# A change to a kernel

A Trainium2 kernel in raw Bass. Each change is traced through the code before it is run; then its result is given, and at the end why.

## The inputs

From the reference program:

~~~python
kernel_name = 'mk_vit_tower_cls_d1_tok_img512_r4_086c2f'
~~~

The reference program's inputs, by name, type and shape:

~~~text
x: float32 [64, 2, 104, 104]
cls_tok: float32 [1, 1, 128]
L0_tok_gamma: float32 [10, 104, 104]
L0_tok_beta: float32 [10, 104, 104]
L0_tok_W: float32 [128, 10, 8, 8]
L0_tok_b: float32 [128]
L0_attn_Wq: float32 [128, 128]
L0_attn_Wk: float32 [128, 128]
L0_attn_Wv: float32 [128, 128]
L0_attn_memory0: float32 [128, 128]
L0_ffn_W: float32 [7, 160, 160]
L0_ffn_b: float32 [7, 160]
~~~

## The kernel

This version passes the check below. Parts that the changes do not touch are left out, as marked.

~~~python
from contextlib import ExitStack
import concourse.bass as bass
from concourse import mybir
F32 = mybir.dt.float32
BF16 = mybir.dt.bfloat16
ALU = mybir.AluOpType
ACT = mybir.ActivationFunctionType
AX = mybir.AxisListType
P = 128
B = 64
E = 128
S = 104
HALF = 4
N = S // (2 * HALF)
PATCHES = N * N
SHIFTS = 5
LR = 0.01
LN_EPS = 1e-5
TOK_EPS = 1e-7
PIXELS = 2 * SHIFTS * S * S
TILES = N
TOKENS = 2 * N
BODIES = N // 2
GROUPS = [range(0, 4), range(4, 7), range(7, 10), range(10, 13)]
TAIL_GROUPS = [range(0, 4), range(4, 7)]
NG = len(GROUPS)
HALF_TILE = N // 2
CLS = TILES - 1
THIRD = [0, 1, 2, 0, 1, 2, 0, 1, 2, 0, 1, 2, 1]
STAT_CHUNKS = [(0, 28), (28, 24), (52, 24), (76, 16), (92, 12)]
STATS = [(0, 4, "mid", 3), (100, 4, "mid", 3), (0, 4, "edge", 2), (100, 4, "edge", 2),
         (4, 48, "edge", 3), (52, 48, "edge", 3)] + [(4 * q, 4, "mid", 5) for q in range(1, 25)]
VECTOR_SHIFTS = {0: [0, 1], 1: [2], 2: [0, 1, 2]}
POOL_SHIFTS = {0: [3], 1: [4], 2: [3, 4]}
PARTS = 3
TERM_ROWS = PARTS * PARTS * 4
SMALLS = 16 * 6
def fixed(r, value):
    return isinstance(r, int) and r == value
def tower(nc, x_rows, x_win, gamma, beta, weight, bias, cls_tok, wq, wk, wv_t, mem_t, ident, same_image, out, parked):
    with ExitStack() as ctx:
        def sb(name, shape, dtype=F32):
            return ctx.enter_context(nc.sbuf_tensor(name, shape, dtype))
        def pb(name):
            return ctx.enter_context(nc.psum_tensor(name, [P, 512], F32))
        def sem(name):
            return ctx.enter_context(nc.semaphore(name))
# ... lines 48 to 52 left out
        wt = sb("wt", [P, SHIFTS, E])
        scaled = sb("scaled", [P, SHIFTS, TOKENS, B])
        terms = sb("terms", [TERM_ROWS, PATCHES // 2 + 1, E], BF16)
# ... lines 56 to 58 left out
        scale_rows = sb("scale_rows", [TERM_ROWS, P], BF16)
# ... lines 60 to 76 left out
        moments = sb("moments", [P, 6])
# ... lines 78 to 84 left out
        result = sb("result", [P, TILES, E])
# ... lines 86 to 95 left out
        conv_ps = [pb("conv0"), pb("conv1")]
# ... lines 97 to 99 left out
        out_ps = [pb("out0"), pb("out1"), pb("out2")]
        images_in = [sem(f"images_in{i}") for i in range(len(STAT_CHUNKS))]
        patch_in = [sem("patch_in_even"), sem("patch_in_odd")]
        first_offsets_in = sem("first_offsets_in")
        offset_in = [sem("offset_in_even"), sem("offset_in_odd")]
# ... lines 105 to 131 left out
        scale_parts_ready = sem("scale_parts_ready")
        scale_rows_ready = sem("scale_rows_ready")
        scaled_vector = sem("scaled_vector")
        scaled_pool = sem("scaled_pool")
        last_pad = sem("last_pad")
        conv_done = sem("conv_done")
        h_ready = sem("h_ready")
        cls_stats_ready = sem("cls_stats_ready")
        mv_ready = sem("mv_ready")
        ln1_var_ready = sem("ln1_var_ready")
        ln1_rstd_ready = sem("ln1_rstd_ready")
        x_hat_ready = sem("x_hat_ready")
        turned = sem("turned")
# ... lines 145 to 150 left out
        h2_ready = sem("h2_ready")
# ... lines 152 to 154 left out
        ln2_rstd_ready = sem("ln2_rstd_ready")
        ln2_affine_ready = sem("ln2_affine_ready")
        result_ready = sem("result_ready")
        def group_no(r, n):
            return NG * r + (n + 1)
        def tile_no(r, k):
            return TILES * r + (k + 1)
        def token_no(r, k, half):
            return TOKENS * r + (2 * k + half + 1)
        def tiles_of(r, n):
            return (TAIL_GROUPS if fixed(r, BODIES) else GROUPS)[n]
        def rows_of(r, k):
            return B if fixed(r, BODIES) and k == HALF_TILE else P
        def parts(r, n):
            tiles = tiles_of(r, n)
            if rows_of(r, tiles[-1]) == B:
                return [(tiles[0], len(tiles) - 1, P), (tiles[-1], 1, B)]
            return [(tiles[0], len(tiles), P)]
        def scaled_rows(r, k):
            return 2 * r + (1 if 2 * k + 1 < N or rows_of(r, k) == B else 2)
        def next_group(r, n, ahead):
            n += ahead
            if n >= NG and not fixed(r, BODIES):
                r, n = r + 1, n - NG
            return None if fixed(r, BODIES) and n >= len(TAIL_GROUPS) else (r, n)
        block = ctx.enter_context(nc.Block())
        @block.sync
        def _(sp):
            def load_patch_row(i, slot):
                sp.dma_start(patch_rows[:, slot], x_win[:, i]).then_inc(patch_in[slot], 16)
            def load_offset_row(i, slot, landed, upper=True, lower=True):
                for a in range(2):
                    if (upper, lower)[a]:
                        for b in range(2):
                            q, src = 32 * (2 * a + b), 32 * (2 * (1 - a) + (1 - b))
                            sp.dma_start(offset_rows[q:q + 32, slot, 1 - b:1 - b + N],
                                         x_win[src:src + 32, i - 1 + a]).then_inc(landed, 16)
            def store(r, n):
                for half in range(2):
                    for k0, count, rows in parts(r, n):
                        if rows == P or not half:
                            sp.dma_start(out[:, bass.ds(token_no(r, k0, half), count, 2)],
                                         result[half * B:half * B + B, k0:k0 + count]).then_inc(stored[n], 16)
            sp.dma_start(gam[:], gamma).then_inc(gamma_in, 16)
            load_patch_row(0, 0)
            sp.wait_ge(pads_ready, 1)
            load_offset_row(0, 0, first_offsets_in, upper=False)
            load_offset_row(1, 1, first_offsets_in)
            sp.dma_start(wt[:], weight).then_inc(tables_in, 16)
            sp.dma_start(bet[:], beta).then_inc(tables_in, 16)
            load_offset_row(2, 2, offset_in[0])
            load_patch_row(1, 1)
            for i, (row, rows) in enumerate(STAT_CHUNKS):
                sp.dma_start(images[:, row:row + rows], x_rows[:, row:row + rows]).then_inc(images_in[i], 16)
            for blk in range(2):
                sp.wait_ge(term_parts_ready, blk + 1)
                count = P if blk == 0 else PATCHES - P
                sp.dma_start(parked[:, blk * P:blk * P + count].rearrange("k p e -> p k e"),
                             term_parts[0:count, blk].rearrange("p a k e -> p (a k) e")).then_inc(terms_parked, 16)
            sp.wait_ge(consts_ready, 1)
            sp.wait_ge(terms_parked, 32)
            for i in range(2 * PARTS):
                half, row = i // PARTS, 2 * PARTS * i
                m = (PATCHES + 1 - half) // 2
                sp.dma_start(terms[row:row + 2 * PARTS, 0:m], parked[:, half:PATCHES:2]).then_inc(terms_in, 16)
            load_offset_row(3, 3, offset_in[1])
            def body(r, patch_count=2, offsets=((True, True), (True, True))):
                for half in range(len(offsets)):
                    sp.wait_ge(offset_in[half], 64 * (r + 1))
                sp.wait_ge(scaled_vector, 2 * r + 2)
                sp.wait_ge(scaled_pool, 2 * r + 2)
                for half in range(patch_count):
                    load_patch_row(2 * r + (2 + half), half)
                for half, (upper, lower) in enumerate(offsets):
                    load_offset_row(2 * r + (4 + half), 2 * (r & 1) + half, offset_in[half], upper, lower)
                if fixed(r, 0):
                    sp.wait_ge(result_ready, 1)
                    sp.dma_start(out[:, 0], result[0:B, CLS]).then_inc(stored[NG - 1], 16)
                else:
                    sp.wait_ge(result_ready, group_no(r - 1, NG - 1) + 1)
                    store(r - 1, NG - 1)
                for n in range(NG - 1):
                    sp.wait_ge(result_ready, group_no(r, n) + 1)
                    store(r, n)
            body(0)
            with sp.Fori(1, BODIES - 2) as r:
                body(r)
            body(BODIES - 2, 2, ((True, True), (True, False)))
            body(BODIES - 1, 1, ())
            for r, n in ((BODIES - 1, NG - 1), (BODIES, 0), (BODIES, 1)):
                sp.wait_ge(result_ready, group_no(r, n) + 1)
                store(r, n)
            for n in range(NG):
                sp.wait_ge(stored[n], 32 * BODIES + (32, 48, 0, 16)[n])
        @block.tensor
        def _(pe):
            def conv(r, n, a, b):
                tiles, ps = tiles_of(r, n), conv_ps[n % 2]
                for i in range(a, min(b, SHIFTS * len(tiles))):
                    k, s = tiles[i // SHIFTS], i % SHIFTS
                    at, rows = (k - tiles[0]) * E, rows_of(r, k)
                    if s == 0:
                        pe.wait_ge(scaled_vector, scaled_rows(r, k))
                        pe.wait_ge(scaled_pool, scaled_rows(r, k))
                    pe.matmul(ps[0:rows, at:at + E], scaled[:, s, 2 * k:2 * k + rows // B], wt[:, s],
                              start=(i == 0), stop=False, skip_group_check=True)
                if b > SHIFTS * len(tiles):
                    for k0, count, rows in parts(r, n):
                        at = (k0 - tiles[0]) * E
                        last = pe.matmul(ps[0:rows, at:at + count * E], scale_rows[:, 0:rows],
                                         terms[:, bass.ds(TILES * r + k0, count)],
                                         start=False, stop=True, skip_group_check=True)
                    last.then_inc(conv_done, 1)
            def turn(r, n):
                pe.wait_ge(x_hat_ready, group_no(r, n) + 1)
                pe.wait_ge(x_hat_t_ready, group_no(r, n))
                tiles = tiles_of(r, n)
                for k in tiles:
                    at, rows = (k - tiles[0]) * P, rows_of(r, k)
                    last = pe.transpose(turn_ps[:, at:at + rows], x_hat[0:rows, k], ident_sb[0:rows, 0:rows])
                last.then_inc(turned, 1)
            def values(r, n, k):
                pe.wait_ge(x_hat_t_ready, group_no(r, n) + 1)
                pe.wait_ge(vr_ready, tile_no(r, k))
                rows = rows_of(r, k)
                pe.matmul(vr_ps[0:rows, 0:2 * E], x_hat_t[:, k, 0:rows], w_vr[:], start=True,
                          stop=True).then_inc(vr_done, 1)
            def update(r, k, half):
                base = half * B
                pe.wait_ge(vr_ready, tile_no(r, k) + 1)
                pe.wait_ge(state_ready, token_no(r, k, half))
                pe.matmul(state_ps[:, 0:E], vr[base:base + B, THIRD[k], E:2 * E],
                          vr[base:base + B, THIRD[k], 0:E], start=False, stop=False,
                          skip_group_check=True).then_inc(state_done, 1)
            def read(r, k, half):
                base = half * B
                pe.wait_ge(state_ready, token_no(r, k, half) + 1)
                if half == 0 and k > 0:
                    pe.wait_ge(h2_ready, tile_no(r, k) - 1)
                last = pe.matmul(out_ps[THIRD[k]][base:base + B, 0:E], x_hat_t[:, k, base:base + B],
                                 state[:, half], start=True, stop=True)
                if half == 1 or rows_of(r, k) == B:
                    last.then_inc(out_done, 1)
            def step(r, n):
                tiles = tiles_of(r, n)
                ahead, after = next_group(r, n, 2), next_group(r, n, 1)
                total = SHIFTS * len(tiles_of(*ahead)) + 1 if ahead else 0
                def conv_share(j):
                    if ahead:
                        if j == 0:
                            pe.wait_ge(h_ready, group_no(*ahead) - 2)
                        conv(*ahead, total * j // (2 * len(tiles)), total * (j + 1) // (2 * len(tiles)))
                for i, k in enumerate(tiles):
                    update(r, k, 0)
                    if after and k == tiles[-1]:
                        turn(*after)
                    conv_share(2 * i)
                    if k != tiles[-1]:
                        values(r, n, k + 1)
                    read(r, k, 0)
                    if rows_of(r, k) == P:
                        update(r, k, 1)
                        if after and k == tiles[-1]:
                            values(*after, tiles_of(*after)[0])
                        conv_share(2 * i + 1)
                        read(r, k, 1)
# ... lines 321 to 335 left out
            pe.wait_ge(small_in, SMALLS)
            pe.matmul(vr_ps[:, 0:E], wk_sb[:], wq_sb[:], start=True, stop=True).then_inc(product_done, 1)
            pe.matmul(state_ps[:, 0:E], wq_sb[:], mem_sb[:], start=True, stop=False, skip_group_check=True)
            pe.wait_ge(x_hat_ready, 1)
            pe.transpose(turn_ps[:, 0:B], x_hat[0:B, CLS], ident_sb[0:B, 0:B]).then_inc(turned, 1)
            pe.wait_ge(x_hat_t_ready, 1)
            pe.wait_ge(w_vr_ready, 2)
            pe.matmul(vr_ps[0:B, 0:2 * E], x_hat_t[:, CLS, 0:B], w_vr[:], start=True,
                      stop=True).then_inc(vr_done, 1)
            conv(0, 0, 0, SHIFTS * len(GROUPS[0]))
            pe.wait_ge(vr_ready, 1)
            pe.matmul(state_ps[:, 0:E], vr[0:B, THIRD[CLS], E:2 * E], vr[0:B, THIRD[CLS], 0:E], start=False,
                      stop=False, skip_group_check=True).then_inc(state_done, 1)
            pe.wait_ge(state_ready, 1)
            pe.wait_ge(term_rows_ready, 2)
            pe.matmul(out_ps[THIRD[CLS]][0:B, 0:E], x_hat_t[:, CLS, 0:B], state[:, 1], start=True,
                      stop=True).then_inc(out_done, 1)
            conv(0, 1, 0, SHIFTS * len(GROUPS[1]))
            pe.wait_ge(sums_ready, 2)
            pe.matmul(out_ps[2][:, 0:2], same_sb[:], sums[:], start=True, stop=True).then_inc(image_sums_done, 1)
            pe.wait_ge(scale_parts_ready, 3)
            pe.wait_ge(ident_bf_ready, 1)
            pe.matmul(out_ps[2][0:TERM_ROWS, 128:256], scale_parts[:].rearrange("p h a b k -> p (h a b k)"),
                      ident_bf[:], start=True, stop=True).then_inc(scales_done, 1)
            pe.wait_ge(scale_rows_ready, 1)
            pe.wait_ge(terms_in, 16 * 2 * PARTS)
            for n in range(2):
                conv(0, n, SHIFTS * len(GROUPS[n]), SHIFTS * len(GROUPS[n]) + 1)
            turn(0, 0)
            values(0, 0, 0)
            with pe.Fori(0, BODIES - 1) as r:
                for n in range(NG):
                    step(r, n)
            for n in range(NG):
                step(BODIES - 1, n)
            for n in range(len(TAIL_GROUPS)):
                step(BODIES, n)
        @block.scalar
        def _(act):
            def rows_out(r, n):
                act.wait_ge(conv_done, group_no(r, n))
                first = tiles_of(r, n)[0]
                for k0, count, rows in parts(r, n):
                    at = (k0 - first) * E
                    last = act.activation(h[0:rows, k0:k0 + count], conv_ps[n % 2][0:rows, at:at + count * E],
                                          ACT.Identity, scale=moments[0:rows, 5:6])
                last.then_inc(h_ready, 1)
            def turn_out(r, n):
                act.wait_ge(turned, group_no(r, n) + 1)
                first = tiles_of(r, n)[0]
                for k0, count, rows in parts(r, n):
                    at = (k0 - first) * P
                    last = act.copy(x_hat_t[:, k0:k0 + count, 0:rows],
                                    turn_ps[:, at:at + (count - 1) * P + rows])
                last.then_inc(x_hat_t_ready, 1)
            def values_out(r, k):
                rows = rows_of(r, k)
                act.wait_ge(vr_done, tile_no(r, k) + 1)
                act.copy(vr[0:rows, THIRD[k]], vr_ps[0:rows, 0:2 * E]).then_inc(vr_ready, 1)
            def state_out(r, k, half):
                act.wait_ge(state_done, token_no(r, k, half) + 1)
                act.copy(state[:, half], state_ps[:, 0:E]).then_inc(state_ready, 1)
            def step(r, n):
                tiles = tiles_of(r, n)
                ahead, after = next_group(r, n, 2), next_group(r, n, 1)
                for k in tiles:
                    state_out(r, k, 0)
                    if k != tiles[-1]:
                        values_out(r, k + 1)
                    elif after:
                        turn_out(*after)
                    if rows_of(r, k) == P:
                        state_out(r, k, 1)
                        if after and k == tiles[-1]:
                            values_out(after[0], tiles_of(*after)[0])
                if ahead:
                    rows_out(*ahead)
            act.dma_start(h[0:B, CLS], cls_tok.partition_broadcast(B)).then_inc(cls_in, 16)
            for tile, src in ((wq_sb, wq), (wk_sb, wk), (wv_sb, wv_t), (mem_sb, mem_t), (ident_sb, ident),
                              (same_sb, same_image)):
                act.dma_start(tile[:], src).then_inc(small_in, 16)
            act.wait_ge(bias_zero, 1)
            act.dma_start(bias_row[0:1, :], bias).then_inc(bias_in, 16)
            act.wait_ge(small_in, SMALLS)
            act.mul(w_vr[:, 0:E], wv_sb[:], LR).then_inc(w_vr_ready, 1)
            for blk in range(2):
                count = P if blk == 0 else PATCHES - P
                act.wait_ge(terms_done, blk + 1)
                act.copy(term_rows[0:count, blk],
                         out_ps[blk][0:count, 0:2 * E]).then_inc(term_rows_ready, 1)
            act.copy(ident_bf[:], ident_sb[:]).then_inc(ident_bf_ready, 1)
            act.wait_ge(product_done, 1)
            act.copy(w_vr[:, E:2 * E], vr_ps[:, 0:E]).then_inc(w_vr_ready, 1)
            act.wait_ge(turned, 1)
            act.copy(x_hat_t[:, CLS, 0:B], turn_ps[:, 0:B]).then_inc(x_hat_t_ready, 1)
            act.wait_ge(vr_done, 1)
            act.copy(vr[0:B, THIRD[CLS]], vr_ps[0:B, 0:2 * E]).then_inc(vr_ready, 1)
            act.wait_ge(state_done, 1)
            act.copy(state[:, 1], state_ps[:, 0:E]).then_inc(state_ready, 1)
            act.wait_ge(scales_done, 1)
            act.copy(scale_rows[:], out_ps[2][0:TERM_ROWS, 128:256]).then_inc(scale_rows_ready, 1)
            rows_out(0, 0)
            rows_out(0, 1)
            turn_out(0, 0)
            values_out(0, 0)
            with act.Fori(0, BODIES - 1) as r:
                for n in range(NG):
                    step(r, n)
            for n in range(NG):
                step(BODIES - 1, n)
            for n in range(len(TAIL_GROUPS)):
                step(BODIES, n)
        def scale_shift(eng, s, i, parity):
            if s == 0:
                windows = patch_rows[:, parity]
            else:
                slot, right = (i + (1 if s < 3 else 0)) & 3, (s - 1) % 2
                windows = offset_rows[:, slot, right:right + N]
            gains = gam[:, s, bass.ds(i * N, N)].unsqueeze(2).to_broadcast([P, N, B])
            return eng.tensor_tensor(scaled[:, s, parity * N:parity * N + N], windows, gains, ALU.mult)
        def scale_part(eng, shares, done, r, n, j, of):
            parity = 0 if n < 2 else 1
            if n not in shares or fixed(r, BODIES) or (fixed(r, BODIES - 1) and parity):
                return
            mine = shares[n]
            part = mine[len(mine) * j // of:len(mine) * (j + 1) // of]
            if not part:
                return
            if part[0] == mine[0] and n != 1:
                last_row = fixed(r, BODIES - 1)
                eng.wait_ge(patch_in[parity], 16 * (r + 2))
                eng.wait_ge(offset_in[0], 64 * (r + (1 + parity)))
                eng.wait_ge(offset_in[1], 64 * (r + 1) - (32 if last_row else 0))
                if last_row:
                    eng.wait_ge(last_pad, 1)
                eng.wait_ge(conv_done, group_no(r, 3 if parity else 1))
            for s in part:
                last = scale_shift(eng, s, 2 * r + (2 + parity), parity)
            if n != 0 and part[-1] == mine[-1]:
                last.then_inc(done, 1)
        def before(r, n):
            if fixed(r, 0) and n == 0:
                return -1, 3, [CLS], None
            r0, n0 = (r, n - 1) if n else (r - 1, NG - 1)
            if n0 == NG - 1:
                return r0, n0, tiles_of(r0, n0), (stored[n0], 32 * r0 + 16)
            return r0, n0, tiles_of(r0, n0), None if fixed(r0, 0) else (stored[n0], 32 * r0)
        @block.vector
        def _(dve):
            def ln1_stats_of(r, n):
                dve.wait_ge(h_ready, group_no(r, n))
                for k in tiles_of(r, n):
                    rows = rows_of(r, k)
                    last = dve.bn_stats(ln1_stats[0:rows, k], h[0:rows, k])
                return last
            def ln1_moments(r, n):
                for k in tiles_of(r, n):
                    rows = rows_of(r, k)
                    last = dve.bn_aggr(ln1_mv[0:rows, k], ln1_stats[0:rows, k])
                return last
            def ln1_add_eps(r, n):
                a, z = tiles_of(r, n)[0], tiles_of(r, n)[-1] + 1
                dve.tensor_scalar(ln1_var[:, a:z], ln1_mv[:, a:z, 1], LN_EPS, None, ALU.add).then_inc(ln1_var_ready, 1)
            def normalise(r, n):
                dve.wait_ge(ln1_rstd_ready, group_no(r, n) + 1)
                for k in tiles_of(r, n):
                    rows = rows_of(r, k)
                    last = dve.tensor_scalar(x_hat[0:rows, k], h[0:rows, k], ln1_mv[0:rows, k, 0:1],
                                             ln1_rstd[0:rows, k:k + 1], ALU.subtract, ALU.mult)
                last.then_inc(x_hat_ready, 1)
            def add_out(r, n, k):
                rows = rows_of(r, k)
                dve.wait_ge(out_done, tile_no(r, k) + 1)
                dve.tensor_tensor(h2[0:rows, k], out_ps[THIRD[k]][0:rows, 0:E], h[0:rows, k],
                                  ALU.add).then_inc(h2_ready, 1)
                dve.wait_ge(h2_ready, tile_no(r, k) + 1)
                last = dve.bn_stats(ln2_stats[0:rows, k], h2[0:rows, k])
                if fixed(r, BODIES) and k == HALF_TILE:
                    last.then_inc(last_stats_ready, 1)
            def ln2_moments(r, n, tiles, _):
                for k in tiles:
                    rows = B if fixed(r, -1) else rows_of(r, k)
                    last = dve.bn_aggr(ln2_mv[0:rows, k], ln2_stats[0:rows, k])
                return last
            def ln2_add_eps(r, n, tiles, _):
                a, z, rows = tiles[0], tiles[-1] + 1, B if fixed(r, -1) else P
                dve.tensor_scalar(ln2_var[0:rows, a:z], ln2_mv[0:rows, a:z, 1], LN_EPS, None,
                                  ALU.add).then_inc(ln2_var_ready, 1)
            def ln2_result(r, n, tiles, slots_free):
                group, rows = group_no(r, n), B if fixed(r, -1) else P
# ... lines 526 to 528 left out
                dve.scalar_tensor_tensor(ln2_shift[0:rows, a:z], ln2_mv[0:rows, a:z, 0], -1.0,
                                         ln2_rstd[0:rows, a:z], ALU.mult, ALU.mult).then_inc(ln2_affine_ready, 1)
                dve.wait_ge(ln2_affine_ready, group + 1)
                if slots_free:
# ... lines 533 to 537 left out
                last.then_inc(result_ready, 1)
            def step(r, n):
                tiles, after, prev = tiles_of(r, n), next_group(r, n, 1), before(r, n)
                if after:
                    ln1_stats_of(*after)
                scale_part(dve, VECTOR_SHIFTS, scaled_vector, r, n, 0, 3)
                add_out(r, n, tiles[0])
                if after:
                    ln1_moments(*after)
                ln2_moments(*prev).then_inc(mv_ready, 1)
                dve.wait_ge(mv_ready, group_no(r, n) + 2)
                if after:
                    ln1_add_eps(*after)
                ln2_add_eps(*prev)
                scale_part(dve, VECTOR_SHIFTS, scaled_vector, r, n, 1, 3)
                if after:
                    normalise(*after)
                add_out(r, n, tiles[1])
                scale_part(dve, VECTOR_SHIFTS, scaled_vector, r, n, 2, 3)
                ln2_result(*prev)
                for k in tiles[2:]:
                    add_out(r, n, k)
# ... lines 560 to 568 left out
            dve.tensor_scalar(ln1_var[0:B, CLS:CLS + 1], ln1_mv[0:B, CLS, 1:2], LN_EPS, None,
                              ALU.add).then_inc(ln1_var_ready, 1)
            dve.wait_ge(gamma_in, 16)
            dve.wait_ge(patch_in[0], 16)
            dve.wait_ge(first_offsets_in, 16 * 6)
            for s in range(3):
                last = scale_shift(dve, s, 0, 0)
            last.then_inc(scaled_vector, 1)
            dve.wait_ge(ln1_rstd_ready, 1)
            dve.tensor_scalar(x_hat[0:B, CLS], h[0:B, CLS], ln1_mv[0:B, CLS, 0:1],
                              ln1_rstd[0:B, CLS:CLS + 1], ALU.subtract, ALU.mult).then_inc(x_hat_ready, 1)
            dve.wait_ge(patch_in[1], 16)
            dve.wait_ge(offset_in[0], 64)
            for s in range(3):
                last = scale_shift(dve, s, 1, 1)
            last.then_inc(scaled_vector, 1)
            for i, (row, rows) in enumerate(STAT_CHUNKS):
                dve.wait_ge(images_in[i], 16)
# ... lines 587 to 597 left out
            dve.tensor_tensor(stat_tmp[:, 0], stats[:, :, 1], stat_w[:, 0], ALU.mult)
            dve.tensor_tensor(stat_tmp[:, 2], stats[:, :, 2], stat_w[:, 1], ALU.mult).then_inc(stats_step, 1)
            dve.wait_ge(stats_step, 2)
            dve.tensor_reduce(sums[:, 0:1], stat_tmp[:, 0], AX.X, ALU.add).then_inc(sums_ready, 1)
            dve.tensor_tensor(stat_tmp[:, 1], stat_tmp[:, 0], stats[:, :, 1], ALU.mult).then_inc(stats_step, 1)
            dve.wait_ge(stats_step, 3)
            dve.tensor_tensor(stat_tmp[:, 0], stat_tmp[:, 1], stat_tmp[:, 2], ALU.add).then_inc(stats_step, 1)
            dve.wait_ge(stats_step, 4)
            dve.tensor_reduce(sums[:, 1:2], stat_tmp[:, 0], AX.X, ALU.add).then_inc(sums_ready, 1)
            dve.wait_ge(image_sums_done, 1)
            dve.tensor_scalar(moments[:, 0:2], out_ps[2][:, 0:2], 1.0 / PIXELS, None, ALU.mult).then_inc(stats_step, 1)
            dve.wait_ge(stats_step, 5)
            dve.tensor_tensor(moments[:, 2:3], moments[:, 0:1], moments[:, 0:1], ALU.mult).then_inc(stats_step, 1)
            dve.wait_ge(stats_step, 6)
            dve.scalar_tensor_tensor(moments[:, 3:4], moments[:, 1:2], TOK_EPS, moments[:, 2:3], ALU.add,
                                     ALU.subtract).then_inc(image_var_ready, 1)
            dve.wait_ge(cols_zero, 1)
            for half in range(2):
                a = half * B
                dve.tensor_scalar(scale_cols[a:a + B, half, 1:2], moments[a:a + B, 0:1], -1.0, None,
                                  ALU.mult).then_inc(cols_ready, 1)
            dve.wait_ge(image_scale_ready, 1)
            for half in range(2):
                a = half * B
                dve.tensor_copy(scale_cols[a:a + B, half, 0:1], moments[a:a + B, 4:5]).then_inc(cols_ready, 1)
            def once_each(cols):
                return cols.unsqueeze(2).to_broadcast([P, 2, PARTS, 2])
# ... lines 625 to 632 left out
                              ALU.subtract).then_inc(scale_parts_ready, 1)
            dve.wait_ge(out_done, 1)
            dve.tensor_tensor(h2[0:B, CLS], out_ps[THIRD[CLS]][0:B, 0:E], h[0:B, CLS],
                              ALU.add).then_inc(h2_ready, 1)
            dve.wait_ge(h2_ready, 1)
            dve.bn_stats(ln2_stats[0:B, CLS], h2[0:B, CLS])
            ln1_stats_of(0, 0).then_inc(first_stats_ready, 1)
            dve.wait_ge(first_stats_ready, 1)
            ln1_moments(0, 0).then_inc(mv_ready, 1)
            dve.wait_ge(mv_ready, 2)
            ln1_add_eps(0, 0)
            normalise(0, 0)
            for n in range(NG):
                step(0, n)
            with dve.Fori(1, BODIES - 1) as r:
                for n in range(NG):
                    step(r, n)
            for n in range(NG):
                step(BODIES - 1, n)
            for n in range(len(TAIL_GROUPS)):
                step(BODIES, n)
            prev = before(BODIES, len(TAIL_GROUPS))
            dve.wait_ge(last_stats_ready, 1)
            ln2_moments(*prev).then_inc(mv_ready, 1)
            dve.wait_ge(mv_ready, group_no(BODIES, len(TAIL_GROUPS)) + 2)
            ln2_add_eps(*prev)
            ln2_result(*prev)
        @block.gpsimd
        def _(pool):
            def ln1_power(r, n):
                a, z = tiles_of(r, n)[0], tiles_of(r, n)[-1] + 1
                pool.wait_ge(ln1_var_ready, group_no(r, n) + 1)
                pool.tensor_tensor(ln1_rstd[:, a:z], ln1_var[:, a:z], powers[:, 1:1 + z - a],
                                   ALU.pow).then_inc(ln1_rstd_ready, 1)
            def ln2_power(r, n, tiles, _):
                a, z, rows = tiles[0], tiles[-1] + 1, B if fixed(r, -1) else P
                pool.wait_ge(ln2_var_ready, group_no(r, n) + 1)
                pool.tensor_tensor(ln2_rstd[0:rows, a:z], ln2_var[0:rows, a:z], powers[0:rows, 1:1 + z - a],
                                   ALU.pow).then_inc(ln2_rstd_ready, 1)
            def step(r, n):
                after = next_group(r, n, 1)
                scale_part(pool, POOL_SHIFTS, scaled_pool, r, n, 0, 2)
                if after:
                    ln1_power(*after)
                ln2_power(*before(r, n))
                scale_part(pool, POOL_SHIFTS, scaled_pool, r, n, 1, 2)
# ... lines 679 to 695 left out
            for s in (3, 4):
                last = scale_shift(pool, s, 0, 0)
            last.then_inc(scaled_pool, 1)
            pool.wait_ge(offset_in[0], 64)
            for s in (3, 4):
                last = scale_shift(pool, s, 1, 1)
            last.then_inc(scaled_pool, 1)
            for blk in range(2):
                m = P if blk == 0 else PATCHES - P
# ... lines 705 to 707 left out
                pool.wait_ge(term_step, 3 * blk + 1)
                pool.tensor_tensor(rest, term_rows[0:m, blk], parts_of[:, 0], ALU.subtract).then_inc(term_step, 1)
                pool.wait_ge(term_step, 3 * blk + 2)
                pool.tensor_copy(parts_of[:, 1], rest).then_inc(term_step, 1)
                pool.wait_ge(term_step, 3 * blk + 3)
                pool.tensor_tensor(parts_of[:, 2], rest, parts_of[:, 1], ALU.subtract).then_inc(term_parts_ready, 1)
            pool.wait_ge(image_var_ready, 1)
            pool.tensor_tensor(moments[:, 4:6], moments[:, 3:4].to_broadcast([P, 2]), powers[:, 0:2],
                               ALU.pow).then_inc(image_scale_ready, 1)
            ln1_power(0, 0)
            for n in range(NG):
                step(0, n)
            with pool.Fori(1, BODIES - 2) as r:
                for n in range(NG):
                    step(r, n)
            pool.wait_ge(scaled_vector, 2 * (BODIES - 1))
            pool.wait_ge(scaled_pool, 2 * (BODIES - 1))
            pool.wait_ge(ln2_rstd_ready, group_no(BODIES - 3, NG - 2) + 1)
            pool.memset(offset_rows[B:P, 1], 0.0).then_inc(last_pad, 1)
            pool.wait_ge(last_pad, 1)
            for r in (BODIES - 2, BODIES - 1):
                for n in range(NG):
                    step(r, n)
            for n in range(len(TAIL_GROUPS)):
                step(BODIES, n)
            ln2_power(*before(BODIES, len(TAIL_GROUPS)))
def kernel(x, cls_tok, L0_tok_gamma, L0_tok_beta, L0_tok_W, L0_tok_b, L0_attn_Wq, L0_attn_Wk, L0_attn_Wv,
           L0_attn_memory0, L0_ffn_W, L0_ffn_b):
# ... lines 736 to 738 left out
    def windows(a):
        m = a.shape[0]
        a = a.reshape(m, 2, N, 2, HALF, N, 2, HALF)
        return a.transpose(3, 6, 1, 4, 7, 0, 2, 5).reshape(P, m, N, N)
# ... lines 743 to 760 left out
    for name, a in arrays.items():
        in_map[name] = np.ascontiguousarray(a)
        args.append(nc.dram_tensor(name, in_map[name].shape, F32, kind="ExternalInput").ap())
    args.append(nc.dram_tensor("out", (B, PATCHES + 1, E), F32, kind="ExternalOutput").ap())
    args.append(nc.dram_tensor("parked", (2 * PARTS, PATCHES, E), BF16, kind="Internal").ap())
# ... lines 766 to 768 left out
~~~

## The check

Each version is built for the chip and then run in the instruction-level simulator with its race detector on. The run must end, and the outputs must be finite and agree with the reference within bounds. A version can fail by a data race, a semaphore race, a deadlock, NaN or inf, wrong values, a read of memory that it has not written, or a refusal by the build. The simulator fills memory that was never written with NaN and refuses most reads of bytes that still belong to an earlier tile. The race detector takes semaphore waits and drains, with what follows from them, as order. Queue order serves between TensorE's matmuls and transposes, except in the row-tile case below; on another engine it does not order a compute instruction's write after an earlier compute instruction's read, whatever the distance. It also counts as data races, when nothing orders them, two engines on one PSUM bank and 32-partition quadrant, reads included; two matmuls from different row tiles of one tiling mode into one bank and quadrant; and two Pool instructions in which different Q7 cores both read or both write the same 16 partitions, the cores being counted from each operand's start partition. A wait on an engine's compute instruction covers its earlier compute instructions. Most reads of SBUF or PSUM bytes last written under another tensor's name are refused, padding included.

## Change 1, to the kernel above

~~~diff
--- before.py
+++ after.py
@@ -30,8 +30,8 @@
 STAT_CHUNKS = [(0, 28), (28, 24), (52, 24), (76, 16), (92, 12)]
 STATS = [(0, 4, "mid", 3), (100, 4, "mid", 3), (0, 4, "edge", 2), (100, 4, "edge", 2),
          (4, 48, "edge", 3), (52, 48, "edge", 3)] + [(4 * q, 4, "mid", 5) for q in range(1, 25)]
-VECTOR_SHIFTS = {0: [0, 1], 1: [2], 2: [0, 1, 2]}
-POOL_SHIFTS = {0: [3], 1: [4], 2: [3, 4]}
+VECTOR_SHIFTS = {0: [0, 1, 2], 2: [0, 1], 3: [2]}
+POOL_SHIFTS = {0: [3, 4], 2: [3], 3: [4]}
 PARTS = 3
 TERM_ROWS = PARTS * PARTS * 4
 SMALLS = 16 * 6
@@ -135,6 +135,9 @@
         scaled_pool = sem("scaled_pool")
         last_pad = sem("last_pad")
         conv_done = sem("conv_done")
+        raw_ready = sem("raw_ready")
+        first_terms_done = sem("first_terms_done")
+        first_terms_ready = sem("first_terms_ready")
         h_ready = sem("h_ready")
         cls_stats_ready = sem("cls_stats_ready")
         mv_ready = sem("mv_ready")
@@ -211,36 +214,55 @@
                 count = P if blk == 0 else PATCHES - P
                 sp.dma_start(parked[:, blk * P:blk * P + count].rearrange("k p e -> p k e"),
                              term_parts[0:count, blk].rearrange("p a k e -> p (a k) e")).then_inc(terms_parked, 16)
+            load_offset_row(3, 3, offset_in[1])
+            sp.wait_ge(scaled_vector, 1)
+            sp.wait_ge(scaled_pool, 1)
+            load_patch_row(2, 0)
             sp.wait_ge(consts_ready, 1)
             sp.wait_ge(terms_parked, 32)
             for i in range(2 * PARTS):
                 half, row = i // PARTS, 2 * PARTS * i
                 m = (PATCHES + 1 - half) // 2
                 sp.dma_start(terms[row:row + 2 * PARTS, 0:m], parked[:, half:PATCHES:2]).then_inc(terms_in, 16)
-            load_offset_row(3, 3, offset_in[1])
-            def body(r, patch_count=2, offsets=((True, True), (True, True))):
-                for half in range(len(offsets)):
-                    sp.wait_ge(offset_in[half], 64 * (r + 1))
-                sp.wait_ge(scaled_vector, 2 * r + 2)
-                sp.wait_ge(scaled_pool, 2 * r + 2)
-                for half in range(patch_count):
-                    load_patch_row(2 * r + (2 + half), half)
-                for half, (upper, lower) in enumerate(offsets):
-                    load_offset_row(2 * r + (4 + half), 2 * (r & 1) + half, offset_in[half], upper, lower)
+            sp.wait_ge(scaled_vector, 2)
+            sp.wait_ge(scaled_pool, 2)
+            sp.wait_ge(offset_in[0], 64)
+            load_patch_row(3, 1)
+            load_offset_row(4, 0, offset_in[0])
+            sp.wait_ge(offset_in[1], 64)
+            load_offset_row(5, 1, offset_in[1])
+            sp.wait_ge(scaled_vector, 3)
+            sp.wait_ge(scaled_pool, 3)
+            load_patch_row(4, 0)
+            def body(r, loads=True, lower=True):
                 if fixed(r, 0):
                     sp.wait_ge(result_ready, 1)
                     sp.dma_start(out[:, 0], result[0:B, CLS]).then_inc(stored[NG - 1], 16)
                 else:
                     sp.wait_ge(result_ready, group_no(r - 1, NG - 1) + 1)
                     store(r - 1, NG - 1)
+                if loads:
+                    for half in range(2):
+                        sp.wait_ge(offset_in[half], 64 * (r + 2))
+                    sp.wait_ge(scaled_vector, 2 * r + 4)
+                    sp.wait_ge(scaled_pool, 2 * r + 4)
+                    load_patch_row(2 * r + 5, 1)
+                    for half in range(2):
+                        load_offset_row(2 * r + (6 + half), 2 * ((r + 1) & 1) + half, offset_in[half],
+                                        lower=lower or half == 0)
                 for n in range(NG - 1):
                     sp.wait_ge(result_ready, group_no(r, n) + 1)
                     store(r, n)
+                if loads:
+                    sp.wait_ge(scaled_vector, 2 * r + 5)
+                    sp.wait_ge(scaled_pool, 2 * r + 5)
+                    load_patch_row(2 * r + 6, 0)
             body(0)
-            with sp.Fori(1, BODIES - 2) as r:
+            with sp.Fori(1, BODIES - 3) as r:
                 body(r)
-            body(BODIES - 2, 2, ((True, True), (True, False)))
-            body(BODIES - 1, 1, ())
+            body(BODIES - 3, lower=False)
+            body(BODIES - 2, loads=False)
+            body(BODIES - 1, loads=False)
             for r, n in ((BODIES - 1, NG - 1), (BODIES, 0), (BODIES, 1)):
                 sp.wait_ge(result_ready, group_no(r, n) + 1)
                 store(r, n)
@@ -265,6 +287,16 @@
                                          terms[:, bass.ds(TILES * r + k0, count)],
                                          start=False, stop=True, skip_group_check=True)
                     last.then_inc(conv_done, 1)
+            def conv_early(n):
+                tiles = GROUPS[n]
+                for k in tiles:
+                    pe.wait_ge(scaled_vector, scaled_rows(0, k))
+                    pe.wait_ge(scaled_pool, scaled_rows(0, k))
+                    for s in range(SHIFTS):
+                        last = pe.matmul(conv_ps[n][:, (k - tiles[0]) * E:(k - tiles[0]) * E + E],
+                                         scaled[:, s, 2 * k:2 * k + 2], wt[:, s], start=(k == tiles[0] and s == 0),
+                                         stop=(s == SHIFTS - 1), skip_group_check=True)
+                last.then_inc(conv_done, 1)
             def turn(r, n):
                 pe.wait_ge(x_hat_ready, group_no(r, n) + 1)
                 pe.wait_ge(x_hat_t_ready, group_no(r, n))
@@ -297,7 +329,7 @@
                     last.then_inc(out_done, 1)
             def step(r, n):
                 tiles = tiles_of(r, n)
-                ahead, after = next_group(r, n, 2), next_group(r, n, 1)
+                ahead, after = next_group(r, n, NG), next_group(r, n, 1)
                 total = SHIFTS * len(tiles_of(*ahead)) + 1 if ahead else 0
                 def conv_share(j):
                     if ahead:
@@ -342,7 +374,7 @@
             pe.wait_ge(w_vr_ready, 2)
             pe.matmul(vr_ps[0:B, 0:2 * E], x_hat_t[:, CLS, 0:B], w_vr[:], start=True,
                       stop=True).then_inc(vr_done, 1)
-            conv(0, 0, 0, SHIFTS * len(GROUPS[0]))
+            conv_early(0)
             pe.wait_ge(vr_ready, 1)
             pe.matmul(state_ps[:, 0:E], vr[0:B, THIRD[CLS], E:2 * E], vr[0:B, THIRD[CLS], 0:E], start=False,
                       stop=False, skip_group_check=True).then_inc(state_done, 1)
@@ -350,17 +382,28 @@
             pe.wait_ge(term_rows_ready, 2)
             pe.matmul(out_ps[THIRD[CLS]][0:B, 0:E], x_hat_t[:, CLS, 0:B], state[:, 1], start=True,
                       stop=True).then_inc(out_done, 1)
-            conv(0, 1, 0, SHIFTS * len(GROUPS[1]))
+            conv_early(1)
+            pe.wait_ge(raw_ready, 1)
+            conv(0, 2, 0, SHIFTS * len(GROUPS[2]))
             pe.wait_ge(sums_ready, 2)
             pe.matmul(out_ps[2][:, 0:2], same_sb[:], sums[:], start=True, stop=True).then_inc(image_sums_done, 1)
+            pe.wait_ge(raw_ready, 2)
+            meanwhile = SHIFTS * (len(GROUPS[3]) - 1)
+            conv(0, 3, 0, meanwhile)
             pe.wait_ge(scale_parts_ready, 3)
             pe.wait_ge(ident_bf_ready, 1)
             pe.matmul(out_ps[2][0:TERM_ROWS, 128:256], scale_parts[:].rearrange("p h a b k -> p (h a b k)"),
                       ident_bf[:], start=True, stop=True).then_inc(scales_done, 1)
+            conv(0, 3, meanwhile, SHIFTS * len(GROUPS[3]))
             pe.wait_ge(scale_rows_ready, 1)
             pe.wait_ge(terms_in, 16 * 2 * PARTS)
             for n in range(2):
+                k0, count = GROUPS[n][0], len(GROUPS[n])
+                pe.matmul(out_ps[2 * n][:, 0:count * E], scale_rows[:], terms[:, k0:k0 + count], start=True,
+                          stop=True).then_inc(first_terms_done, 1)
+            for n in range(2, NG):
                 conv(0, n, SHIFTS * len(GROUPS[n]), SHIFTS * len(GROUPS[n]) + 1)
+            pe.wait_ge(h_ready, 2)
             turn(0, 0)
             values(0, 0, 0)
             with pe.Fori(0, BODIES - 1) as r:
@@ -397,8 +440,8 @@
                 act.copy(state[:, half], state_ps[:, 0:E]).then_inc(state_ready, 1)
             def step(r, n):
                 tiles = tiles_of(r, n)
-                ahead, after = next_group(r, n, 2), next_group(r, n, 1)
-                for k in tiles:
+                after, evacuated = next_group(r, n, 1), next_group(r, n, NG - 1)
+                for i, k in enumerate(tiles):
                     state_out(r, k, 0)
                     if k != tiles[-1]:
                         values_out(r, k + 1)
@@ -408,8 +451,9 @@
                         state_out(r, k, 1)
                         if after and k == tiles[-1]:
                             values_out(after[0], tiles_of(*after)[0])
-                if ahead:
-                    rows_out(*ahead)
+                    if evacuated and i == 0:
+                        act.wait_ge(h2_ready, tile_no(r, tiles[0]))
+                        rows_out(*evacuated)
             act.dma_start(h[0:B, CLS], cls_tok.partition_broadcast(B)).then_inc(cls_in, 16)
             for tile, src in ((wq_sb, wq), (wk_sb, wk), (wv_sb, wv_t), (mem_sb, mem_t), (ident_sb, ident),
                               (same_sb, same_image)):
@@ -432,10 +476,19 @@
             act.copy(vr[0:B, THIRD[CLS]], vr_ps[0:B, 0:2 * E]).then_inc(vr_ready, 1)
             act.wait_ge(state_done, 1)
             act.copy(state[:, 1], state_ps[:, 0:E]).then_inc(state_ready, 1)
+            for n in range(2):
+                act.wait_ge(conv_done, n + 1)
+                k0, count = GROUPS[n][0], len(GROUPS[n])
+                act.copy(result[:, k0:k0 + count], conv_ps[n][:, 0:count * E]).then_inc(raw_ready, 1)
             act.wait_ge(scales_done, 1)
             act.copy(scale_rows[:], out_ps[2][0:TERM_ROWS, 128:256]).then_inc(scale_rows_ready, 1)
-            rows_out(0, 0)
-            rows_out(0, 1)
+            for n in range(2):
+                act.wait_ge(first_terms_done, n + 1)
+                k0, count = GROUPS[n][0], len(GROUPS[n])
+                act.activation(h[:, k0:k0 + count], out_ps[2 * n][:, 0:count * E], ACT.Identity,
+                               scale=moments[:, 5:6]).then_inc(first_terms_ready, 1)
+            act.wait_ge(h_ready, 2)
+            rows_out(0, 2)
             turn_out(0, 0)
             values_out(0, 0)
             with act.Fori(0, BODIES - 1) as r:
@@ -454,24 +507,24 @@
             gains = gam[:, s, bass.ds(i * N, N)].unsqueeze(2).to_broadcast([P, N, B])
             return eng.tensor_tensor(scaled[:, s, parity * N:parity * N + N], windows, gains, ALU.mult)
         def scale_part(eng, shares, done, r, n, j, of):
-            parity = 0 if n < 2 else 1
-            if n not in shares or fixed(r, BODIES) or (fixed(r, BODIES - 1) and parity):
+            if n not in shares or (isinstance(r, int) and r > BODIES - 2):
                 return
+            parity = 1 if n == 0 else 0
             mine = shares[n]
             part = mine[len(mine) * j // of:len(mine) * (j + 1) // of]
             if not part:
                 return
-            if part[0] == mine[0] and n != 1:
-                last_row = fixed(r, BODIES - 1)
-                eng.wait_ge(patch_in[parity], 16 * (r + 2))
-                eng.wait_ge(offset_in[0], 64 * (r + (1 + parity)))
-                eng.wait_ge(offset_in[1], 64 * (r + 1) - (32 if last_row else 0))
+            if part[0] == mine[0] and n != 3:
+                last_row = fixed(r, BODIES - 2) and not parity
+                eng.wait_ge(patch_in[parity], 16 * (r + (3 - parity)))
+                eng.wait_ge(offset_in[0], 64 * (r + 2))
+                eng.wait_ge(offset_in[1], 64 * (r + (2 - parity)) - (32 if last_row else 0))
                 if last_row:
                     eng.wait_ge(last_pad, 1)
-                eng.wait_ge(conv_done, group_no(r, 3 if parity else 1))
+                eng.wait_ge(conv_done, group_no(r, 3) if parity else group_no(r + 1, 1))
             for s in part:
-                last = scale_shift(eng, s, 2 * r + (2 + parity), parity)
-            if n != 0 and part[-1] == mine[-1]:
+                last = scale_shift(eng, s, 2 * r + (4 - parity), parity)
+            if n != 2 and part[-1] == mine[-1]:
                 last.then_inc(done, 1)
         def before(r, n):
             if fixed(r, 0) and n == 0:
@@ -636,6 +689,16 @@
                               ALU.add).then_inc(h2_ready, 1)
             dve.wait_ge(h2_ready, 1)
             dve.bn_stats(ln2_stats[0:B, CLS], h2[0:B, CLS])
+            dve.wait_ge(patch_in[0], 32)
+            dve.wait_ge(conv_done, 2)
+            for s in range(2):
+                last = scale_shift(dve, s, 2, 0)
+            last.then_inc(scaled_vector, 1)
+            for n in range(2):
+                k0, z = GROUPS[n][0], GROUPS[n][-1] + 1
+                dve.wait_ge(first_terms_ready, n + 1)
+                dve.scalar_tensor_tensor(h[:, k0:z], result[:, k0:z], moments[:, 5:6], h[:, k0:z], ALU.mult,
+                                         ALU.add).then_inc(h_ready, 1)
             ln1_stats_of(0, 0).then_inc(first_stats_ready, 1)
             dve.wait_ge(first_stats_ready, 1)
             ln1_moments(0, 0).then_inc(mv_ready, 1)
@@ -644,11 +707,12 @@
             normalise(0, 0)
             for n in range(NG):
                 step(0, n)
-            with dve.Fori(1, BODIES - 1) as r:
+            with dve.Fori(1, BODIES - 2) as r:
                 for n in range(NG):
                     step(r, n)
-            for n in range(NG):
-                step(BODIES - 1, n)
+            for r in (BODIES - 2, BODIES - 1):
+                for n in range(NG):
+                    step(r, n)
             for n in range(len(TAIL_GROUPS)):
                 step(BODIES, n)
             prev = before(BODIES, len(TAIL_GROUPS))
@@ -711,9 +775,14 @@
                 pool.tensor_copy(parts_of[:, 1], rest).then_inc(term_step, 1)
                 pool.wait_ge(term_step, 3 * blk + 3)
                 pool.tensor_tensor(parts_of[:, 2], rest, parts_of[:, 1], ALU.subtract).then_inc(term_parts_ready, 1)
+            pool.wait_ge(conv_done, 2)
+            pool.wait_ge(offset_in[1], 64)
+            for s in (3, 4):
+                scale_shift(pool, s, 2, 0)
             pool.wait_ge(image_var_ready, 1)
             pool.tensor_tensor(moments[:, 4:6], moments[:, 3:4].to_broadcast([P, 2]), powers[:, 0:2],
                                ALU.pow).then_inc(image_scale_ready, 1)
+            scale_shift(pool, 2, 2, 0).then_inc(scaled_pool, 1)
             ln1_power(0, 0)
             for n in range(NG):
                 step(0, n)
@@ -721,7 +790,7 @@
                 for n in range(NG):
                     step(r, n)
             pool.wait_ge(scaled_vector, 2 * (BODIES - 1))
-            pool.wait_ge(scaled_pool, 2 * (BODIES - 1))
+            pool.wait_ge(scaled_pool, 2 * (BODIES - 1) + 1)
             pool.wait_ge(ln2_rstd_ready, group_no(BODIES - 3, NG - 2) + 1)
             pool.memset(offset_rows[B:P, 1], 0.0).then_inc(last_pad, 1)
             pool.wait_ge(last_pad, 1)
~~~

### Trace

1. Hunks in order.
- `VECTOR_SHIFTS`/`POOL_SHIFTS`: shares move from groups 0,1,2 to 0,2,3.
- New semaphores `raw_ready`, `first_terms_done`, `first_terms_ready`.
- Sync: offset row 3 moves earlier; patch rows 2, 3, 4 and offset rows 4, 5 become prologue loads; `body(r)` loads patch rows 2r+5, 2r+6 and offsets 2r+6, 2r+7; loop is now r=1..2.
- Tensor: `conv_early`, conv lookahead NG; conv(0,2) and conv(0,3) in the prologue; term products go to `out_ps[0]` and `out_ps[2]`.
- Scalar: raw copies into `result`, term activations into `h`, `rows_out` three groups ahead behind an `h2_ready` wait.
- `scale_part`: new parities, thresholds and rows.
- Vector: row 2 scaling, `h = result*moments + h`, loop r=1..3.
- Pool: row 2 shifts 3,4,2; pad wait 2*(BODIES-1)+1.

2. Constants: N=13, BODIES=6, `group_no(r,n)`=4r+n+1. Write g=4r+n. Tiles 0..6 touch the even row, tiles 6..12 the odd row.

3. Banks of conv. Tensor step g builds group g+4 in `conv_ps[g%2]` after `pe.wait_ge(h_ready, group_no(*ahead) - 2)`, value g+3. `h_ready` reaches g+3 when group g+2, the previous holder, is evacuated. Step 0 needs 3: two Vector increments plus `rows_out(0, 2)`. Step 1 needs 4: `rows_out(0,3)`, issued in Scalar step 0. In general `rows_out(g+3)` waits `conv_done` g+4, reached by Tensor step g-1. The last trips: Tensor (5,0) and (5,1) take (6,0) and (6,1), (5,2) takes None; Scalar (5,0),(5,1),(5,2) take (5,3),(6,0),(6,1). All groups are covered once.

4. Does `rows_out(g+3)` overwrite `h` still read by group g-1? `act.wait_ge(h2_ready, tile_no(r, tiles[0]))` is 13r+k0+1; `add_out` of tile k brings it to 13r+k+2, so tile k0-1 is finished. Statistics and normalisation of that group are earlier Vector instructions. At (0,0) the value 1 covers the CLS addition before tile 12 is overwritten.

5. Scaling counts. Row i must give count i+1. Group 0 of body r scales row 2r+3, Vector parts [0],[1],[2], increment at j=2. Groups 2 and 3 scale row 2r+4; `n != 2` leaves the increment to group 3, where [2] falls at j=2, and Pool's [4] at j=1 of 2. With rows 0, 1, 2 in the prologue, count 3 is followed by 4 at (0,0), 5 at (0,3), up to row 12, count 13, at (4,3). Tensor step (r,0) needs 2r+3; tile 6 at (r,1) needs 2r+4; tail tile 6 needs 13. All are produced earlier.

6. Overwrite of `scaled`. Odd row 2r+3 waits `group_no(r, 3)`: tiles 6..12 of body r consumed. Even row 2r+4 waits `group_no(r + 1, 1)`: tiles 0..6 of body r+1 consumed. Both thresholds equal g+4, reached in Tensor step g-1, which does not need Vector or Pool step g. Hence no circular wait arises here.

7. Load thresholds. Odd patch row 2r+3 is increment r+2 of its semaphore; even row 2r+4 is r+3; the code says `16 * (r + (3 - parity))`. Offset 2r+4 gives 64(r+2) on `offset_in[0]`. Offset 2r+3 gives 64(r+1), 2r+5 gives 64(r+2) on `offset_in[1]`; the formula matches each parity. Row 12 at r=4 needs 352: five full odd loads (3..11) are 320, plus 32 from row 13 with `lower=False`. The row 13 call is in `body(3)`. Since DMA increments mix when two loads share a semaphore, as the Trainium skill's page "DMA: Bandwidth & Descriptors" warns, the gates matter: each new offset load follows `offset_in[half]` at the full previous value, and each patch load follows a scaling count whose Vector producer waited for the earlier patch.

8. Slot reuse. Body r writes offset 2r+6 over 2r+2, read by rows 2r+1 and 2r+2; offset 2r+7 over 2r+3, read by rows 2r+2 and 2r+3. Counts 2r+4 on both engines finish row 2r+3. Middle trip r=2: slots 2 and 3 take offsets 10 and 11 over 6 and 7 after count 8. In the prologue offsets 4 and 5 replace 0 and 1 after count 2; patch row 2 follows count 1, row 3 count 2, row 4 count 3.

9. Row 2 on Vector uses shift 1, slot (2+1)&3=3, offset row 3. Is its arrival ordered? The new Vector lines wait only `patch_in[0]` and `conv_done`. Pool executes `pool.wait_ge(offset_in[1], 64)` before the power carrying `image_scale_ready`, and Vector has already passed `dve.wait_ge(image_scale_ready, 1)`. The order follows through that semaphore. Pool's shift 2 uses the same slot after its own wait; its shifts 3,4 use slot 2, already waited.

10. Prologue cycle check. Pool waits `conv_done` 2, which needs counts 2, `term_rows_ready` 2 and the CLS steps, all earlier. Offset row 3 is issued after `term_parts_ready` 2, which Pool gave before this wait. Tensor waits `raw_ready` 1 and 2; Scalar gives them before waiting for `scales_done`. Vector then gets image sums and scales. No edge points back.

11. Who writes the raw values? Scalar copies `conv_ps[n]` into `result[:, k0:...]`, tiles 0..6, after `conv_done`; conv(0,2) and conv(0,3) reuse the banks after `raw_ready` 1 and 2. `out_ps[0]` was drained before `term_rows_ready` 2; `out_ps[2]` was read by Vector before `scale_parts_ready` and by Scalar before `scale_rows_ready`. Each product fits: 512 and 384 fp32 columns, and starts its own group. `pe.wait_ge(h_ready, 2)` protects both banks before the token reads.

12. `conv_early` clears the bank's bits once with `start`, then writes disjoint columns, accumulating five shifts per tile. This agrees with the zero-region rule in the Trainium skill's "PSUM — Partial Sum Buffer". Scale times (raw + terms) is algebraically unchanged.

13. The in-place Vector operation has same-quadrant SBUF inputs, `result` and `h`, and identical output and second-input patterns. `first_terms_ready` follows Scalar's raw copies too. Statistics wait for `h_ready` 1 and 2, so the later Vector overwrite of `result` at (0,1) follows an observed completion. Two engines increment `h_ready`, but `act.wait_ge(h_ready, 2)` orders the hand-over.

14. Final pad. Offset row 13 uses slot 1; its old contents, row 9, serve rows 8 and 9, finished at count 10. Pool's last instruction in (3,3) is now shift 4 rather than `ln2_power`; `scaled_pool` 11 covers it before the partial-partition `memset`, so differing Q7 cores are separated. The DMA writes partitions 0..63, the fill 64..127. Vector reads after `last_pad` 1.

15. Result slots. SP body r waits for count 2r+4 between stores; Vector step (r,0) supplies it before its own `ln2_result`, and needs only patch 2r+3 and offset 2r+4 from the preceding body or prologue. The patch wait for 2r+5 is met in (r,3) before that result. Totals on `stored` do not change. `ln2_result` is partly left out; its printed `slots_free` arguments keep their values.

16. Forecast: nothing traced reaches a fault. The riskiest new access is Vector's shift 1 read of slot 3 without a direct `offset_in[1]` wait, closed by `dve.wait_ge(image_scale_ready, 1)`. The version should complete with correct values; residual risk is a missed indirect ordering.

Verdict before the run: it passes the check (chance of passing: 85 in 100).

### Result

The version passed the check.

## Why change 1 passed

A near version failed with a data race:

~~~text
RaceCondition: Serialization hazard (Pool instruction with Q7 core 4 writing SBUF partitions 64-79 then Pool instruction with Q7 core 0 writing SBUF partitions 64-79): the earlier instruction is Pool instruction #84 and engine Pool is only synchronized with Pool instructions through #83 when the current instruction issues; two Q7 cores both reading, or both writing, the same 16 SBUF partitions at the same time can corrupt data and hang the Pool engine (seen on trn2 hardware). Make the Pool engine wait for the earlier instruction's completion before it issues the current one.
Earlier instruction:
[cut]
~~~

From that version to this one:

~~~diff
--- before.py
+++ after.py
@@ -791,5 +791,5 @@
                     step(r, n)
             pool.wait_ge(scaled_vector, 2 * (BODIES - 1))
-            pool.wait_ge(scaled_pool, 2 * (BODIES - 1))
+            pool.wait_ge(scaled_pool, 2 * (BODIES - 1) + 1)
             pool.wait_ge(ln2_rstd_ready, group_no(BODIES - 3, NG - 2) + 1)
             pool.memset(offset_rows[B:P, 1], 0.0).then_inc(last_pad, 1)
~~~

The easiest place to break is the final pad. The new `POOL_SHIFTS` puts shift 4 in group 3. There `[4]` falls in the second half of Pool's step, after `ln2_power`. Pool's last instruction before the pad is therefore a `scale_shift` over all 128 partitions, starting at partition 0.

The `memset` of `offset_rows[B:P, 1]` starts at partition 64. Counted from the start partition, as the message shows, its core 0 writes partitions 64-79, which core 4 wrote in the preceding instruction. The message states the rule: Pool must wait for that earlier instruction's completion.

Pool's count is 3 after the prologue and 3 + 2*4 = 11 after bodies 0 to 3. Count 10 already arrives in (3,0), so the near version's wait for 10 left the (3,3) instruction uncovered. Its `ln2_rstd_ready` wait reaches only the earlier `ln2_power`. That likely explains the message's "through #83" against #84.

`pool.wait_ge(scaled_pool, 2 * (BODIES - 1) + 1)` waits for 11, the increment on that last `scale_shift`. Before the change, 10 was Pool's final count there, and the last instruction, `ln2_power`, was covered by the `ln2_rstd_ready` wait.

On a chip. No chip run of this version is shown, and a pass in the simulator leaves that open.

The trace in hindsight. Step 14 decided it: it found shift 4 last in (3,3), set its increment at 11 and named the differing Q7 cores.

Step 15 is false where it says Vector step (r,0) "needs only patch 2r+3 and offset 2r+4". `scale_part` also waits for `offset_in[1]` at 64(r+1), which is offset row 2r+3, and for `conv_done` at `group_no(r, 3)`. Both are met earlier, so its conclusion stands.

Step 15 also touched the partly left-out `ln2_result` and relied only on its printed arguments. The pass settles, for the simulator, step 16's doubt about a missed indirect order, the shift 1 read of slot 3 included.

To carry over. When work moves between groups on Pool and a later Pool instruction starts at another partition, find the new last instruction before it. Then recount the semaphore so that the wait reaches that instruction's own increment.
